# A change to a kernel

A Trainium2 kernel in Tile. Each change is traced through the code before it is run; then its result is given, and at the end why.

## The inputs

From the reference program:

~~~python
kernel_name = 'mk_prb_d2_jaxref_r8_6c70c0'
~~~

The reference program's inputs, by name, type and shape:

~~~text
L0_attn_x: float32 [16, 512, 128]
L0_attn_Wq: float32 [128, 128]
L0_attn_Wk: float32 [128, 128]
L0_attn_Wv: float32 [128, 128]
L0_attn_Wo: float32 [128, 128]
L0_ffn_router_w: float32 [8, 128]
L0_ffn_w_fc: float32 [8, 512, 128]
L0_ffn_w_proj: float32 [8, 128, 512]
L0_ffn_shared_fc: float32 [512, 128]
L0_ffn_shared_proj: float32 [128, 512]
L1_attn_spectral_basis: float32 [2, 512, 32]
L1_attn_W_qkv: float32 [384, 128]
L1_attn_W_out: float32 [128, 128]
L1_attn_a: float32 []
L1_attn_b: float32 []
L1_attn_dt: float32 []
L1_ffn_W_r: float32 [128, 128]
L1_ffn_W_k: float32 [128, 128]
L1_ffn_W_v: float32 [128, 128]
L1_ffn_mu_r: float32 [128]
L1_ffn_mu_k: float32 [128]
~~~

## The kernel

This version passes the check below. Parts that the changes do not touch are left out, as marked.

~~~python
from contextlib import ExitStack
import concourse.bass as bass
import concourse.tile as tile
# ... lines 4 to 32 stand in the diff
    for name, n in layout:
        out[name] = (at, at + n)
# ... lines 35 to 40 stand in the diff
    nc = tc.nc
    V, S, G = nc.vector, nc.scalar, nc.gpsimd
    fixed = ctx.enter_context(tc.tile_pool(name="fixed", bufs=1))
    p2 = ctx.enter_context(tc.tile_pool(name="p2", bufs=2))
    p3 = ctx.enter_context(tc.tile_pool(name="p3", bufs=3))
    tiny = ctx.enter_context(tc.tile_pool(name="tiny", bufs=2))
    ps_big = ctx.enter_context(tc.tile_pool(name="ps_big", bufs=2, space=bass.MemoryType.PSUM))
    ps_one = ctx.enter_context(tc.tile_pool(name="ps_one", bufs=4, space=bass.MemoryType.PSUM))
    def big(name):
        return ps_big.tile([P, 2, 512], F32, tag="big", name=name)
# ... lines 51 to 91 stand in the diff
    omk = fixed.tile([P, 1], F32, tag="omk", name="omk")
    V.tensor_scalar(omr, w_("mu_r"), -1.0, 1.0, ALU.mult, ALU.add)
    V.tensor_scalar(omk, w_("mu_k"), -1.0, 1.0, ALU.mult, ALU.add)
    alpha = fixed.tile([P, 1], F32, tag="alpha", name="alpha")
    rda = fixed.tile([P, 1], F32, tag="rda", name="rda")
    V.tensor_scalar_mul(alpha, w_("dt"), 1.0 / TAU)
    V.tensor_scalar(rda, alpha, w_("b"), 1.0, ALU.mult, ALU.add)
    V.reciprocal(rda, rda)
    V.tensor_mul(rda, rda, alpha)
    eps = fixed.tile([P, 1], F32, tag="eps", name="eps")
    V.memset(eps, LN_EPS)
    gate_bias = fixed.tile([P, 1], F32, tag="gate_bias", name="gate_bias")
# ... lines 104 to 113 stand in the diff
    for i in range(2):
        vs = fixed.tile([P, NT, 8, PAIR + 2], F32, tag=f"vstrips{i}", name=f"vstrips{i}")
        V.memset(vs, 1.0)
        vstrips.append(vs)
    states = []
    for i in range(NT - 1):
        st = fixed.tile([P, 8, 32], F32, tag=f"state{i}", name=f"state{i}")
        V.memset(st, 0.0)
        states.append(st)
    maxima = []
    for i in range(2):
        m = fixed.tile([P, NT, NG, 32], F32, tag=f"maxima{i}", name=f"maxima{i}")
        V.memset(m, 0.0)
        maxima.append(m)
    def layernorm_T(xs, xT, name):
        st = tiny.tile([P, NT, 6], F32, tag="ln_st", name=f"ln_st_{name}")
        mv = tiny.tile([P, NT, 2], F32, tag="ln_mv", name=f"ln_mv_{name}")
        for t in range(NT):
            V.bn_stats(st[:, t, :], xs[:, t, :])
            V.bn_aggr(mv[:, t, :], st[:, t, :])
# ... lines 134 to 140 stand in the diff
            )
        pt = one(f"ln_ps_{name}")
# ... lines 143 to 160 stand in the diff
        def first(o, values, largest):
            V.tensor_tensor(o, values, wide(largest), ALU.is_equal)
            V.tensor_tensor(o, o, rank, ALU.mult)
            row_max(top, o)
            V.tensor_tensor(o, o, wide(top), ALU.is_equal)
        row_max(mx, lg)
        V.tensor_tensor(pr, lg, wide(mx), ALU.subtract)
        S.activation(pr, pr, AF.Exp)
        V.tensor_reduce(sm.rearrange("p t o -> p (t o)"), pr, AX.X, ALU.add)
        V.reciprocal(sm, sm)
        V.tensor_tensor(pr, pr, wide(sm), ALU.mult)
        row_max(m1, pr)
        first(s1, pr, m1)
# ... lines 174 to 195 stand in the diff
            for i in range(2):
                t = 2 * tp + i
                nc.tensor.matmul(
                    pq[:, i, 0 : 3 * D], xnT[:, t * P : (t + 1) * P],
                    wqkv0.rearrange("p s d -> p (s d)"), start=True, stop=True,
                )
            ts_ = slice(2 * tp, 2 * tp + 2)
            by_cos = p2.tile([P, 2, 2 * D], F32, tag="by_cos", name=f"by_cos_{b}_{tp}", bufs=1)
            by_sin = p2.tile([P, 2, 2 * D], F32, tag="by_sin", name=f"by_sin_{b}_{tp}", bufs=1)
            qk = pq[:, :, 0 : 2 * D].rearrange("p t (n d) -> p t n d", d=4)
            for o, table in ((by_cos, cos), (by_sin, sin)):
                V.tensor_tensor(
                    o.rearrange("p t (n d) -> p t n d", d=4), qk,
                    table[:, ts_, :].unsqueeze(2).to_broadcast([P, 2, 2 * H * 2, 4]), ALU.mult,
                )
            v = pq[:, :, 2 * D : 3 * D]
# ... lines 212 to 218 stand in the diff
                return a.rearrange("p t (h two d) -> p (t h) two d", two=2, d=4)
            c, s, r = halves(by_cos), halves(by_sin), halves(qr[:, ts_, :])
# ... lines 221 to 227 stand in the diff
        yield
        pst = one(f"state_{b}")
        for t in range(NT - 1):
            nc.tensor.matmul(
                pst[:, 0 : 8 * (PAIR + 2)], qr[:, t, D : 2 * D],
                vs[:, t, :, :].rearrange("p s e -> p (s e)"),
                start=(t == 0), stop=(t == NT - 2), skip_group_check=True,
            )
            V.tensor_tensor(
                states[t][:, :, 0 : PAIR + 2],
                pst[:, 0 : 8 * (PAIR + 2)].rearrange("p (s e) -> p s e", e=PAIR + 2), blocks,
                ALU.mult,
            )
            yield
        pts = []
        for s in range(2):
            pt = one(f"qkT_ps_{b}_{s}")
            for t in range(NT):
                nc.tensor.transpose(
# ... lines 247 to 257 stand in the diff
        def scores(u, o):
            kT = kTs[2 * u + o]
            scs = [big(f"sc0_{b}_{u}_{o}_{pr}") for pr in range(2)]
            for t in range(NT):
                cols = slice(t * P, (t + 1) * P)
                for j in range(4):
                    rows = slice(32 * j, 32 * j + 32)
                    nc.tensor.matmul(
                        scs[j // 2][:, j % 2, cols], kT[rows, cols], qT[rows, cols],
                        start=True, stop=True,
                    )
            ams = []
            for pr, sc in enumerate(scs):
                am = p3.tile([P, 2, 512], F32, tag="probs", name=f"am_{b}_{u}_{o}_{pr}", bufs=4)
# ... lines 272 to 276 left out
                ams.append(am)
            return ams
        oTs = []
        for u in range(2):
            ams = scores(u, 0)
            yield
            po = one(f"o0_{b}_{u}")
            for t in range(1, NT):
                cols = slice(t * P, (t + 1) * P)
                nc.tensor.matmul(
                    po[:, cols],
                    states[t - 1][:, 4 * u : 4 * u + 4, :].rearrange("p j e -> p (j e)"),
                    qT[:, cols], start=(t == 1), stop=False, skip_group_check=True,
                )
            for o in range(2):
                for t in range(NT):
# ... lines 293 to 299 stand in the diff
                yield
# ... lines 301 to 311 stand in the diff
                t = 2 * tp + i
                for u in range(2):
                    c = (2 * i + u) * P
                    nc.tensor.transpose(ph[:, c : c + P], oTs[u][:, t * P : (t + 1) * P], ident)
            ho = ph.rearrange("p (s e) -> p s e", e=32)
            den = tiny.tile([P, 16, 2], F32, tag="den", name=f"den_{b}_{tp}")
            V.tensor_scalar_max(den, ho[:, :, PAIR : PAIR + 2], DEN_EPS)
            V.reciprocal(den, den)
            V.tensor_tensor(
                o[:, 2 * tp : 2 * tp + 2, :].rearrange("p t (s o d) -> p (t s) o d", o=2, d=DH),
                ho[:, :, 0:PAIR].rearrange("p s (o d) -> p s o d", d=DH),
# ... lines 323 to 375 stand in the diff
            return tiny.tile([P, n], F32, tag=f"gf_{tag}", name=f"gf_{tag}_{b}", bufs=1)
        rl, en, sc, cur, v, w, z, g = (new(x) for x in ("rl", "en", "sc", "cur", "v", "w", "z", "g"))
        V.reciprocal(rl, sums)
        V.tensor_mul(en, sums, rl)
        V.tensor_scalar_max(sc, en, 1e-6)
        V.reciprocal(cur, sc)
        V.tensor_mul(cur, cur, en)
        S.activation(g, en, AF.Tanh, bias=gate_bias, scale=5.0)
        V.tensor_scalar(g, g, 0.45, 0.55, ALU.mult, ALU.add)
        V.tensor_mul(cur, cur, g)
        V.tensor_scalar_mul(v, cur, w_("dt"))
        V.tensor_scalar(w, v, w_("a"), rda, ALU.add, ALU.mult)
# ... lines 388 to 394 left out
        V.scalar_tensor_tensor(v, z, w_("dt"), v, ALU.mult, ALU.add)
        V.tensor_scalar(v, v, 3.0, -3.0, ALU.min, ALU.max)
        V.tensor_mul(v, v, sc)
        S.activation(g, v, AF.Tanh, scale=0.5)
        V.tensor_scalar(g, g, 0.25, 0.75, ALU.mult, ALU.add)
        V.tensor_mul(z, en, g)
        V.tensor_scalar_add(z, z, 1e-8)
        V.reciprocal(z, z)
        V.tensor_mul(rl, rl, g)
        V.tensor_mul(rl, rl, z)
        return rl
    def chunked_attention(xT, b, put):
        vp = vpads[1]
        pv = one(f"v1_{b}")
        for t in range(NT):
            cols = slice(t * P, (t + 1) * P)
# ... lines 411 to 418 stand in the diff
            pq = one(f"q1_{b}_{u}")
# ... lines 420 to 426 stand in the diff
            nc.tensor.matmul(
                pk, wqk1[:, 2 + u, :, :].rearrange("p j e -> p (j e)"), xT, start=True, stop=True
# ... lines 429 to 435 stand in the diff
                kas.append(ka)
                yield
            mx = maxima[u]
            for o in range(2):
                for t in range(NT):
                    n = (t + 1) * P
                    for pr in range(2):
                        sc = big(f"sc1_{b}_{u}_{o}_{t}_{pr}")
                        for jj in range(2):
                            r = 32 * (2 * pr + jj)
                            nc.tensor.matmul(
                                sc[:, jj, 0:n], qa[r : r + KROWS, t * P : (t + 1) * P],
                                kas[o][r : r + KROWS, 0:n], start=True, stop=True,
                            )
                        V.tensor_reduce(
                            mx[:, t, 2 * pr : 2 * pr + 2, PAIR + o], sc[:, :, 0:n], AX.X, ALU.max
# ... lines 452 to 461 left out
        oTs = []
        qm, kas = yield from operands(0)
        for u in range(2):
            ahead = operands(u + 1) if u == 0 else iter(())
            got = None
            po = one(f"o1_{b}_{u}")
            def probabilities(o, kc, pr):
                n = T - kc * P
                sc = big(f"st1_{b}_{u}_{o}_{kc}_{pr}")
                for jj in range(2):
                    r = 32 * (2 * pr + jj)
                    nc.tensor.matmul(
                        sc[:, jj, 0:n], kas[o][r : r + KROWS, kc * P : (kc + 1) * P],
                        qm[r : r + KROWS, kc * P : T], start=True, stop=True,
                    )
                ex = p3.tile([P, 2, 512], F32, tag="probs", name=f"ex_{b}_{u}_{o}_{kc}_{pr}", bufs=4)
                S.activation(ex[:, :, 0:n], sc[:, :, 0:n], AF.Exp, scale=DH ** -0.5)
                return ex
            def by_values(ex, o, kc, pr):
# ... lines 481 to 487 stand in the diff
            before = []
            for o in range(2):
                for kc in range(NT):
                    exs = [(probabilities(o, kc, pr), o, kc, pr) for pr in range(2)]
                    for args in before:
                        by_values(*args)
                    before = exs
                    yield
                    for _ in range(2):
                        try:
                            next(ahead)
                        except StopIteration as done:
                            got = done.value or got
# ... lines 501 to 513 stand in the diff
                t = 2 * tp + i
                for u in range(2):
                    c = (2 * i + u) * P
                    nc.tensor.transpose(po[:, c : c + P], oTs[u][:, t * P : (t + 1) * P], ident)
            ho = po.rearrange("p (s e) -> p s e", e=32)
            ts_ = slice(2 * tp, 2 * tp + 2)
            V.tensor_copy(
                sums[:, ts_, :].rearrange("p t (s o) -> p (t s) o", o=2), ho[:, :, PAIR : PAIR + 2]
            )
            S.copy(o[:, ts_, :].rearrange("p t (s e) -> p (t s) e", e=PAIR), ho[:, :, 0:PAIR])
            yield
        fac = gate_factor(sums.rearrange("p t h -> p (t h)"), b)
# ... lines 526 to 532 stand in the diff
            m = p2.tile([P, T], F32, tag=tag, name=f"{tag}_{b}", bufs=1)
            V.tensor_scalar_mul(m, xp[:, 0:T], om)
            V.scalar_tensor_tensor(m, xp[:, 1 : T + 1], w_(mu), m, ALU.mult, ALU.add)
            mixed.append(m)
        xr, xk = mixed
        pk = one(f"cm_k_{b}")
        nc.tensor.matmul(pk, w_("wk"), xk, start=True, stop=True)
        kk = xk
        S.activation(kk, pk, AF.Relu)
        G.tensor_tensor(kk, kk, kk, ALU.mult)
        pr, pv = one(f"cm_r_{b}"), one(f"cm_v_{b}")
# ... lines 544 to 550 stand in the diff
            cols = slice(t * P, (t + 1) * P)
            nc.tensor.matmul(pv[:, cols], kk[:, cols], w_("wv"), start=True, stop=True)
# ... lines 553 to 584 stand in the diff
            nc.tensor.matmul(py[:, cols], oT[:, cols], w_("wo1"), start=True, stop=True)
        V.tensor_tensor(base, base, py, ALU.add)
# ... lines 587 to 598 stand in the diff
                running.remove(least)
def _constants():
    import numpy as np
    f = np.float32
    c = {}
    c["ident"] = np.eye(P, dtype=f)
    i = np.arange(P)
    c["causal"] = (i[None, :] >= i[:, None]).astype(f)
    e = np.arange(PAIR + 2)
    head = np.where(e < PAIR, e // DH, e - PAIR)[None, None, :] + 2 * np.arange(8)[None, :, None]
    row = (i // DH) % 4
    row = 8 * (row // 2) + 2 * (i // 32) + row % 2
    c["blocks"] = (head == row[:, None, None]).astype(f).reshape(P, -1)
    c["pick"] = ((i // DH) % 4 == np.arange(4)[:, None]).T.astype(f)
    aug_q, aug_k = np.zeros((4, 32, T), f), np.zeros((4, 32, 2, T), f)
    parity = np.zeros((4, 32, 2), f)
    for o in range(2):
        aug_k[:, PAIR + o, o] = 1.0
        parity[:, o * DH : (o + 1) * DH, o] = 1.0
    for t in range(NT):
        aug_q[:, PAIR + 2 + t, t * P : t * P + P // 2] = HIDDEN
        aug_k[:, PAIR + 2 + t, :, t * P + P // 2 : (t + 1) * P] = 1.0
    c["aug_q"], c["aug_k"] = aug_q.reshape(P, T), aug_k.reshape(P, 2 * T)
    c["parity"] = parity.reshape(P, 2)
    inv = (f(10000.0) ** (-np.arange(4, dtype=f) / f(4))).astype(f)
# ... lines 624 to 630 stand in the diff
    import concourse.bacc as bacc
    from concourse.bass_utils import run_bass_kernel_spmd
    x = np.asarray(inputs["L0_attn_x"])
    def given(name):
        return np.asarray(inputs[name])
    def column(name):
        return np.broadcast_to(given(name).reshape(-1, 1), (P, 1))
    wq, wk, wv = np.split(given("L1_attn_W_qkv"), 3, axis=0)
    padded = np.zeros((D, 2, H, 32), x.dtype)
    padded[:, 0, :, :DH] = wq.T.reshape(D, H, DH)
    padded[:, 1, :, :DH] = wk.T.reshape(D, H, DH)
    s = {
        "wqkv0": np.concatenate([given(f"L0_attn_W{n}").T for n in "qkv"], axis=1),
        "wo0": given("L0_attn_Wo").T,
        "router": given("L0_ffn_router_w").T,
# ... lines 646 to 657 left out
    w_fc = np.concatenate([given("L0_ffn_w_fc"), given("L0_ffn_shared_fc")[None]])
    w_proj = np.concatenate([given("L0_ffn_w_proj"), given("L0_ffn_shared_proj")[None]])
# ... lines 660 to 668 left out
    args = [
        nc.dram_tensor(k, v.shape, mybir.dt.from_np(v.dtype), kind="ExternalInput").ap()
        for k, v in arrays.items()
    ]
    args.append(nc.dram_tensor("out_0", (B, T, D), F32, kind="ExternalOutput").ap())
# ... lines 674 to 677 left out
~~~

## The check

Each version is built for the chip and then run in the instruction-level simulator with its race detector on. The run must end, and the outputs must be finite and agree with the reference within bounds. A version can fail by a data race, a semaphore race, a deadlock, NaN or inf, wrong values, a read of memory that it has not written, or a refusal by the build. The simulator fills memory that was never written with NaN and refuses most reads of bytes that still belong to an earlier tile. Tile gives a tile its slot at its first write; tiles of one tag take their slots in the order in which the code first writes them, while other ready work may be reordered; a deadlock over slots is found when the kernel is built.

## Change 1, to the kernel above

~~~diff
--- before.py
+++ after.py
@@ -4,29 +4,38 @@
 from concourse import mybir
 from concourse._compat import with_exitstack
 F32 = mybir.dt.float32
+I32 = mybir.dt.int32
+U32 = mybir.dt.uint32
 AF = mybir.ActivationFunctionType
 ALU = mybir.AluOpType
 AX = mybir.AxisListType
 P = 128
 B, T, D = 16, 512, 128
 NT = T // P
+E, FF = 8, 512
+NF = FF // P
 H, DH = 16, 8
 NG = 4
-E, FF = 8, 512
-NF = FF // P
 LN_EPS = 1e-5
 DEN_EPS = 1e-6
+GS = 4
+GT = GS * NT
+QUAD = 4
+SLOT_TILES = -(-((2 * GT * P + E * (P - 1)) // P) // QUAD) * QUAD
 TAU = 12.5
 HIDDEN = -(2.0 ** 100)
 PAIR = 2 * DH
 KROWS = PAIR + 2 + 4
+VPAD = (H - 1) * (PAIR + 2) + 32
 _SMALL = (
     ("wqkv0", 3 * D), ("wo0", D), ("router", E), ("wqk1", 2 * NG * P), ("wv1", D), ("wo1", D),
     ("wr", D), ("wk", D), ("wv", D), ("mu_r", 1), ("mu_k", 1), ("a", 1), ("b", 1), ("dt", 1),
 )
+_STAYS = ("wo0", "router", "wv1", "wo1", "wr", "wk", "wv", "mu_r", "mu_k", "a", "b", "dt")
 _CONST = (
     ("ident", P), ("causal", P), ("blocks", 8 * (PAIR + 2)), ("pick", 4), ("aug_q", T), ("aug_k", 2 * T), ("parity", 2),
-    ("cos", NT * 4), ("sin", NT * 4), ("rank", NT * E),
+    ("cos", NT * 4), ("sin", NT * 4), ("rank", E),
+    ("upper", P), ("ones", P), ("tile", SLOT_TILES),
 )
 def _columns(layout):
     at, out = 0, {}
@@ -35,6 +44,7 @@
         at += n
     return out, at
 _SMALL_AT, _SMALL_N = _columns(_SMALL)
+_STAYS_AT, _STAYS_N = _columns([(name, n) for name, n in _SMALL if name in _STAYS])
 _CONST_AT, _CONST_N = _columns(_CONST)
 @with_exitstack
 def two_layers(ctx: ExitStack, tc: tile.TileContext, x, small, const, w_fc, w_proj, out):
@@ -51,41 +61,50 @@
     def one(name):
         return ps_one.tile([P, 512], F32, tag="one", name=name)
     const_sb = fixed.tile([P, _CONST_N], F32, tag="const", name="const_sb")
-    small_sb = fixed.tile([P, _SMALL_N], F32, tag="small", name="small_sb")
-    wfc = fixed.tile([P, E + 1, FF], F32, tag="wfc", name="wfc")
-    wpj = fixed.tile([P, E + 1, NF, D], F32, tag="wpj", name="wpj")
-    def load_x(b):
-        xs = p3.tile([P, NT, D], F32, tag="xs", name=f"xs_{b}", bufs=4)
+    small_sb = fixed.tile([P, _STAYS_N], F32, tag="small", name="small_sb")
+    wfc_s = fixed.tile([P, FF], F32, tag="wfc_s", name="wfc_s")
+    wpj_s = fixed.tile([P, NF, D], F32, tag="wpj_s", name="wpj_s")
+    memory = ctx.enter_context(tc.tile_pool(name="memory", bufs=1, space=bass.MemoryType.DRAM))
+    def load_x(b, tag, bufs):
+        xs = p2.tile([P, NT, D], F32, tag=tag, name=f"{tag}_{b}", bufs=bufs)
         nc.sync.dma_start(xs, x[b].rearrange("(t p) d -> p t d", p=P))
         return xs
-    xs = {0: load_x(0)}
+    xs = {}
+    x_in = {b: load_x(b, "x_in", 2) for b in range(2)}
     nc.scalar.dma_start(const_sb, const)
-    nc.sync.dma_start(small_sb, small)
-    for e in (E, *range(E)):
-        nc.sync.dma_start(wfc[:, e, :], w_fc[:, e, :])
-        nc.sync.dma_start(wpj[:, e, :, :], w_proj[:, e, :, :])
+    raw = {}
+    for name in ("wqkv0", "wqk1"):
+        lo, hi = _SMALL_AT[name]
+        raw[name] = p3.tile([P, 1024], F32, tag="probs", name=f"raw_{name}", bufs=4)
+        nc.sync.dma_start(raw[name][:, 0 : hi - lo], small[:, lo:hi])
+    for names in (_STAYS[:2], _STAYS[2:]):
+        (lo, _), (_, hi) = _SMALL_AT[names[0]], _SMALL_AT[names[-1]]
+        (slo, _), (_, shi) = _STAYS_AT[names[0]], _STAYS_AT[names[-1]]
+        nc.sync.dma_start(small_sb[:, slo:shi], small[:, lo:hi])
+    nc.sync.dma_start(wfc_s, w_fc[:, E, :])
+    nc.sync.dma_start(wpj_s, w_proj[:, E, :, :])
     def c_(name):
         lo, hi = _CONST_AT[name]
         return const_sb[:, lo:hi]
     def w_(name):
-        lo, hi = _SMALL_AT[name]
+        lo, hi = _STAYS_AT[name]
         return small_sb[:, lo:hi]
     ident, causal = c_("ident"), c_("causal")
     blocks = c_("blocks").rearrange("p (s e) -> p s e", e=PAIR + 2)
     wqkv0 = fixed.tile([P, 3, D], F32, tag="wqkv0", name="wqkv0")
-    given0 = w_("wqkv0").rearrange("p (s u j e) -> p s u j e", s=3, u=2, j=4)
+    given0 = raw["wqkv0"][:, 0 : 3 * D].rearrange("p (s u j e) -> p s u j e", s=3, u=2, j=4)
     for s in range(2):
         V.tensor_copy(
             wqkv0[:, s, :].rearrange("p (j u e) -> p u j e", u=2, j=4), given0[:, s, :, :, :]
         )
-    V.tensor_copy(wqkv0[:, 2, :], w_("wqkv0")[:, 2 * D : 3 * D])
-    rank = c_("rank").rearrange("p (t e) -> p t e", e=E)
+    V.tensor_copy(wqkv0[:, 2, :], raw["wqkv0"][:, 2 * D : 3 * D])
+    rank = c_("rank").unsqueeze(1).to_broadcast([P, GT, E])
     cos = c_("cos").rearrange("p (t d) -> p t d", d=4)
     sin = c_("sin").rearrange("p (t d) -> p t d", d=4)
     aug_k = c_("aug_k").rearrange("p (o t) -> p o t", o=2)
     wqk1 = fixed.tile([P, 4, 4, 32], F32, tag="wqk1", name="wqk1")
     V.memset(wqk1, 0.0)
-    given1 = w_("wqk1").rearrange("p (su j o e) -> p su j o e", su=4, j=4, o=2)
+    given1 = raw["wqk1"].rearrange("p (su j o e) -> p su j o e", su=4, j=4, o=2)
     for o in range(2):
         V.tensor_copy(wqk1[:, :, :, o * DH : (o + 1) * DH], given1[:, :, :, o, 0:DH])
     omr = fixed.tile([P, 1], F32, tag="omr", name="omr")
@@ -104,10 +123,14 @@
     V.memset(gate_bias, -2.5)
     vpads = []
     for i in range(2):
-        vp = fixed.tile([P, NT, H, 32], F32, tag=f"vpad{i}", name=f"vpad{i}")
+        vp = fixed.tile([P, NT, VPAD], F32, tag=f"vpad{i}", name=f"vpad{i}")
         G.memset(vp, 0.0)
         vpads.append(vp)
-    for vp in vpads:
+    def by_head(vp):
+        return vp[:, :, 0 : H * (PAIR + 2)].rearrange("p t (h e) -> p t h e", e=PAIR + 2)
+    def strip(vp, t, head):
+        return vp[:, t, head * (PAIR + 2) : head * (PAIR + 2) + 32]
+    for vp in map(by_head, vpads):
         for o in range(2):
             G.memset(vp[:, :, o::2, PAIR + o : PAIR + o + 1], 1.0)
     vstrips = []
@@ -134,7 +157,7 @@
         rstd = tiny.tile([P, NT], F32, tag="ln_rstd", name=f"ln_rstd_{name}")
         S.activation(rstd, mv[:, :, 1], AF.Sqrt, bias=eps, scale=1.0)
         V.reciprocal(rstd, rstd)
-        xn = p2.tile([P, NT, D], F32, tag="xn", name=f"xn_{name}", bufs=1)
+        xn = p2.tile([P, NT, D], F32, tag="xn", name=f"xn_{name}", bufs=GS + 1)
         for t in range(NT):
             V.tensor_scalar(
                 xn[:, t, :], xs[:, t, :], mv[:, t, 0:1], rstd[:, t : t + 1], ALU.subtract, ALU.mult
@@ -143,18 +166,15 @@
         for t in range(NT):
             nc.tensor.transpose(pt[:, t * P : (t + 1) * P], xn[:, t, :], ident)
         S.copy(xT, pt)
-    def route(xnT, b):
-        pl = one(f"rt_ps_{b}")
-        lg = pl[:, 0 : NT * E].rearrange("p (t e) -> p t e", e=E)
-        for t in range(NT):
-            nc.tensor.matmul(
-                lg[:, t, :], xnT[:, t * P : (t + 1) * P], w_("router"), start=True, stop=True
-            )
+        return xn
+    def route(lg, g):
         def new(tag, n=E):
-            return tiny.tile([P, NT, n], F32, tag=f"rt_{tag}", name=f"rt_{tag}_{b}")
+            return tiny.tile([P, GT, n], F32, tag=f"rt_{tag}", name=f"rt_{tag}_{g}", bufs=1)
+        def kept(tag):
+            return tiny.tile([P, GT, 1], F32, tag=f"rt_{tag}", name=f"rt_{tag}_{g}", bufs=2)
         def wide(a):
-            return a.to_broadcast([P, NT, E])
-        mx, sm, m1, m2, top = new("mx", 1), new("sm", 1), new("m1", 1), new("m2", 1), new("top", 1)
+            return a.to_broadcast([P, GT, E])
+        mx, sm, top, m1, m2 = new("mx", 1), new("sm", 1), new("top", 1), kept("m1"), kept("m2")
         pr, s1, s2, p_2 = new("pr"), new("s1"), new("s2"), new("p2")
         def row_max(o, i):
             V.tensor_reduce(o.rearrange("p t o -> p (t o)"), i, AX.X, ALU.max)
@@ -174,22 +194,83 @@
         V.scalar_tensor_tensor(p_2, s1, -2.0, pr, ALU.mult, ALU.add)
         row_max(m2, p_2)
         first(s2, p_2, m2)
-        V.tensor_tensor(m1, m1, m2, ALU.add)
-        V.tensor_scalar_max(m1, m1, 1e-9)
-        V.reciprocal(m1, m1)
-        V.tensor_tensor(s1, s1, s2, ALU.add)
-        V.tensor_tensor(s1, s1, pr, ALU.mult)
-        V.tensor_tensor(s1, s1, wide(m1), ALU.mult)
-        return s1
-    def tokens_to_heads(o, tag, name):
+        V.tensor_tensor(sm, m1, m2, ALU.add)
+        V.tensor_scalar_max(sm, sm, 1e-9)
+        V.reciprocal(sm, sm)
+        V.tensor_tensor(m1, m1, sm, ALU.mult)
+        V.tensor_tensor(m2, m2, sm, ALU.mult)
+        return s1, s2, m1, m2
+    def places(s1, s2, g):
+        def new(tag, shape, dtype=F32, bufs=1):
+            return tiny.tile(shape, dtype, tag=f"pl_{tag}", name=f"pl_{tag}_{g}", bufs=bufs)
+        both = new("both", [P, GT, E])
+        V.tensor_tensor(both, s1, s2, ALU.add)
+        pc = one(f"pl_ps_{g}")
+        n = GT * E
+        flat = both.rearrange("p t e -> p (t e)")
+        nc.tensor.matmul(pc[:, 0:n], c_("upper"), flat, start=True, stop=True)
+        nc.tensor.matmul(pc[:, n : 2 * n], c_("ones"), flat, start=True, stop=True)
+        above = pc[:, 0:n].rearrange("p (t e) -> p t e", e=E)
+        here = pc[:, n : 2 * n].rearrange("p (t e) -> p t e", e=E)
+        sums = [new(f"sum{i}", [P, 2 * GT, E]) for i in range(2)]
+        for a in sums:
+            V.memset(a[:, 0:GT, :], 0.0)
+        V.tensor_copy(sums[0][:, GT:, :], here)
+        step, at = 1, 0
+        while step < GT:
+            a, o = sums[at], sums[1 - at]
+            V.tensor_tensor(o[:, GT:, :], a[:, GT:, :], a[:, GT - step : 2 * GT - step, :], ALU.add)
+            step, at = 2 * step, 1 - at
+        upto = sums[at]
+        tiles = [new(f"tiles{i}", [P, 2 * E]) for i in range(3)]
+        for a in tiles:
+            V.memset(a[:, 0:E], 0.0)
+        own = tiles[2][:, E:]
+        V.tensor_scalar(
+            own, upto[:, 2 * GT - 1, :], 1.0 / P, (P / 2 - 0.5) / P, ALU.mult, ALU.add
+        )
+        V.tensor_scalar_add(own, own, 2.0 ** 23)
+        V.tensor_scalar_add(own, own, -(2.0 ** 23))
+        a, step, k = tiles[2], 1, 0
+        while step < E:
+            o = tiles[k]
+            V.tensor_tensor(o[:, E:], a[:, E:], a[:, E - step : 2 * E - step], ALU.add)
+            a, step, k = o, 2 * step, 1 - k
+        ends = a[:, E:]
+        base = new("base", [P, E])
+        V.tensor_tensor(base, ends, own, ALU.subtract)
+        V.tensor_scalar_mul(base, base, float(P))
+        pos = new("pos", [P, GT, E])
+        V.tensor_tensor(pos, above, upto[:, GT - 1 : 2 * GT - 1, :], ALU.add)
+        V.tensor_tensor(pos, pos, base.unsqueeze(1).to_broadcast([P, GT, E]), ALU.add)
+        slots = []
+        for i, s in enumerate((s1, s2)):
+            V.tensor_tensor(s, s, pos, ALU.mult)
+            f = new("slotf", [P, GT])
+            V.tensor_reduce(f, s, AX.X, ALU.add)
+            slot = new(f"slot{i}", [P, GT], U32, bufs=2)
+            V.tensor_copy(slot, f)
+            slots.append(slot)
+        ef = new("ef", [1, SLOT_TILES])
+        V.memset(ef, 0.0)
+        for e in range(E):
+            V.scalar_tensor_tensor(
+                ef, c_("tile")[0:1, :], ends[0:1, e : e + 1], ef, ALU.is_ge, ALU.add
+            )
+        V.tensor_scalar_min(ef, ef, E - 1.0)
+        expert = new("expert", [1, SLOT_TILES], I32, bufs=2)
+        V.tensor_copy(expert, ef)
+        return slots, expert
+    def tokens_to_heads(o, name):
         pt = one(f"oh_{name}")
         for t in range(NT):
             nc.tensor.transpose(pt[:, t * P : (t + 1) * P], o[:, t, :], ident)
-        oT = p2.tile([P, T], F32, tag=tag, name=f"oT_{name}", bufs=1)
+        oT = p2.tile([P, T], F32, tag="o", name=f"oT_{name}", bufs=4)
         S.copy(oT, pt)
         return oT
     def linear_attention(xnT, b, put):
         vp, vs = vpads[0], vstrips[b % 2]
+        vh = by_head(vp)
         qr = p2.tile([P, NT, 2 * D], F32, tag="qr", name=f"qr_{b}", bufs=1)
         for tp in range(NT // 2):
             pq = big(f"qkv_{b}_{tp}")
@@ -212,7 +293,7 @@
             S.copy(vs[:, ts_, :, 0:PAIR], v.rearrange("p t (s e) -> p t s e", e=PAIR))
             for o in range(2):
                 S.copy(
-                    vp[:, ts_, o::2, o * DH : (o + 1) * DH],
+                    vh[:, ts_, o::2, o * DH : (o + 1) * DH],
                     v.rearrange("p t (s o d) -> p t s o d", o=2, d=DH)[:, :, :, o, :],
                 )
             def halves(a):
@@ -221,7 +302,7 @@
             G.tensor_tensor(r[:, :, 0, :], c[:, :, 0, :], s[:, :, 1, :], ALU.subtract)
             G.tensor_tensor(r[:, :, 1, :], s[:, :, 0, :], c[:, :, 1, :], ALU.add)
             yield
-        ex = p2.tile([P, NT, 2 * D], F32, tag="phi", name=f"phi_{b}", bufs=1)
+        ex = p2.tile([P, NT, 2 * D], F32, tag="hid", name=f"phi_{b}", bufs=4)
         V.tensor_scalar_min(ex, qr, 0.0)
         S.activation(ex, ex, AF.Exp)
         V.scalar_tensor_tensor(qr, qr, 0.0, ex, ALU.max, ALU.add)
@@ -247,11 +328,11 @@
                     pt[:, t * P : (t + 1) * P], qr[:, t, s * D : (s + 1) * D], ident
                 )
             pts.append(pt)
-        qT = p2.tile([P, T], F32, tag="q0T", name=f"q0T_{b}", bufs=1)
+        qT = p2.tile([P, T], F32, tag="qT", name=f"q0T_{b}", bufs=3)
         S.copy(qT, pts[0])
         kTs = []
         for r in range(4):
-            kT = p2.tile([P, T], F32, tag=f"k0T{r}", name=f"k0T_{b}_{r}", bufs=1)
+            kT = p2.tile([P, T], F32, tag="kT", name=f"k0T_{b}_{r}", bufs=6)
             S.activation(kT, pts[1], AF.Copy, scale=c_("pick")[:, r : r + 1])
             kTs.append(kT)
         yield
@@ -293,7 +374,7 @@
                     cols = slice(t * P, (t + 1) * P)
                     for j in range(4):
                         nc.tensor.matmul(
-                            po[32 * j : 32 * j + 32, cols], vp[:, t, 8 * u + 2 * j + o, :],
+                            po[32 * j : 32 * j + 32, cols], strip(vp, t, 8 * u + 2 * j + o),
                             ams[j // 2][:, j % 2, cols], start=False, stop=(o == 1),
                             skip_group_check=True,
                         )
@@ -301,11 +382,11 @@
                 if o == 0:
                     ams = scores(u, 1)
                     yield
-            oT = p2.tile([P, T], F32, tag="oTs0", name=f"oTs0_{b}_{u}", bufs=2)
+            oT = p2.tile([P, T], F32, tag="oTs", name=f"oTs0_{b}_{u}", bufs=4)
             S.copy(oT, po)
             oTs.append(oT)
             yield
-        o = p2.tile([P, NT, D], F32, tag="o0", name=f"o0n_{b}", bufs=1)
+        o = p2.tile([P, NT, D], F32, tag="o", name=f"o0n_{b}", bufs=4)
         for tp in range(NT // 2):
             ph = one(f"ho_a0_{b}_{tp}")
             for i in range(2):
@@ -323,53 +404,173 @@
                 den.unsqueeze(3).to_broadcast([P, 16, 2, DH]), ALU.mult,
             )
             yield
-        put(tokens_to_heads(o, "oT0", f"a0_{b}"))
-    def mixture(xs, xnT, oT, comb, b):
-        def hidden(h, e, fp):
-            ph = big(f"h_ps_{b}_{e}_{fp}")
+        put(tokens_to_heads(o, f"a0_{b}"))
+    def shared_expert(b, xnT, oT):
+        xs[b] = load_x(b, "xs", 2 * GS - 1)
+        hs = [
+            p2.tile([P, 2, T], F32, tag="hid", name=f"h_{b}_{fp}", bufs=4) for fp in range(2)
+        ]
+        for fp in range(2):
+            ph = big(f"h_ps_{b}_{fp}")
             for i in range(2):
                 f = 2 * fp + i
                 nc.tensor.matmul(
-                    ph[:, i, :], wfc[:, e, f * P : (f + 1) * P], xnT, start=True, stop=True
-                )
-            hf = h[:, 2 * fp : 2 * fp + 2, :]
+                    ph[:, i, :], wfc_s[:, f * P : (f + 1) * P], xnT, start=True, stop=True
+                )
+            hf = hs[fp]
             S.activation(hf, ph, AF.Relu)
             (V if fp else G).tensor_tensor(hf, hf, hf, ALU.mult)
-        def project(h, py, e, t):
+            yield
+        py = one(f"y_{b}").rearrange("p (t d) -> p t d", d=D)
+        for t in range(NT):
             cols = slice(t * P, (t + 1) * P)
-            if e == E:
-                nc.tensor.matmul(py[:, t, :], oT[:, cols], w_("wo0"), start=True, stop=False)
+            nc.tensor.matmul(py[:, t, :], oT[:, cols], w_("wo0"), start=True, stop=False)
             for f in range(NF):
                 nc.tensor.matmul(
-                    py[:, t, :], h[:, f, cols], wpj[:, e, f, :],
-                    start=(f == 0 and e != E), stop=(f == NF - 1),
-                )
-        def gather(py, e):
-            if e == E:
-                V.tensor_tensor(xs, py, xs, ALU.add)
-                return
+                    py[:, t, :], hs[f // 2][:, f % 2, cols], wpj_s[:, f, :], start=False, stop=(f == NF - 1)
+                )
+            yield
+        V.tensor_tensor(xs[b], py, xs[b], ALU.add)
+    rows_in, rows_out, routed = {}, {}, {}
+    def dispatch(g):
+        lg = tiny.tile([P, GT, E], F32, tag="lg", name=f"lg_{g}", bufs=1)
+        xns = []
+        for k in range(GS):
+            b = g * GS + k
+            if b not in x_in:
+                x_in[b] = load_x(b, "x_in", 2)
+            xnTs[b] = p2.tile([P, T], F32, tag="xnT", name=f"xnT_{b}", bufs=2 * GS - 1)
+            xns.append(layernorm_T(x_in.pop(b), xnTs[b], f"0_{b}"))
+            pl = one(f"rt_ps_{b}")
             for t in range(NT):
+                nc.tensor.matmul(
+                    pl[:, t * E : (t + 1) * E], xnTs[b][:, t * P : (t + 1) * P], w_("router"),
+                    start=True, stop=True,
+                )
+            S.copy(
+                lg[:, k * NT : (k + 1) * NT, :].rearrange("p t e -> p (t e)"), pl[:, 0 : NT * E]
+            )
+            yield
+        s1, s2, share1, share2 = route(lg, g)
+        yield
+        slots, expert = places(s1, s2, g)
+        yield
+        rows = memory.tile([SLOT_TILES * P, D], F32, tag=f"rows{g}", name=f"rows_{g}")
+        sent = []
+        for k in range(GS):
+            for t in range(NT):
+                for slot in slots:
+                    i = nc.gpsimd.indirect_dma_start(
+                        out=rows[:, :],
+                        out_offset=bass.IndirectOffsetOnAxis(
+                            ap=slot[:, k * NT + t : k * NT + t + 1], axis=0
+                        ),
+                        in_=xns[k][:, t, :], in_offset=None,
+                    ).ins
+                    for before in sent:
+                        tc.declare_no_dep(i, before, reason="the slots differ")
+                    sent.append(i)
+            yield
+        rows_in[g] = (rows, sent)
+        routed[g] = (slots, (share1, share2), expert)
+    def after(i, others):
+        for o in others:
+            tc.add_manual_dep(
+                i, o.name,
+                mybir.DependencyInfo(mybir.DependencyClass.Sync, mybir.DependencyReason.DATA),
+                reason="any of them may have written the rows",
+            )
+    def slot_tiles(g):
+        rows, sent = rows_in.pop(g)
+        expert = routed[g][2]
+        results = memory.tile([SLOT_TILES * P, D], F32, tag=f"results{g}", name=f"results_{g}")
+        def fetch_rows(q):
+            xg = p2.tile([P, QUAD, D], F32, tag="xg", name=f"xg_{g}_{q}")
+            i = nc.sync.dma_start(
+                xg, rows[q * QUAD * P : (q + 1) * QUAD * P, :].rearrange("(i p) d -> p i d", p=P)
+            )
+            after(i.ins, sent)
+            return xg
+        def fetch_weights(n):
+            e = nc.sync.value_load(expert[0:1, n : n + 1], min_val=0, max_val=E - 1)
+            wf = p2.tile([P, FF], F32, tag="wf", name=f"wf_{g}_{n}", bufs=4)
+            nc.sync.dma_start(wf, w_fc[:, bass.ds(e, 1), :].rearrange("p o f -> p (o f)"))
+            wp = p2.tile([P, NF, D], F32, tag="wp", name=f"wp_{g}_{n}", bufs=4)
+            nc.sync.dma_start(
+                wp, w_proj[:, bass.ds(e, 1), :, :].rearrange("p o f d -> p (o f) d")
+            )
+            return wf, wp
+        def columns(xg, q):
+            pt = one(f"xgT_ps_{g}_{q}")
+            for i in range(QUAD):
+                nc.tensor.transpose(pt[:, i * P : (i + 1) * P], xg[:, i, :], ident)
+            xgT = p2.tile([P, QUAD * P], F32, tag="xgT", name=f"xgT_{g}_{q}")
+            S.copy(xgT, pt)
+            return xgT
+        def hidden(xgT, ws, q, pair):
+            ph = big(f"hg_ps_{g}_{q}_{pair}")
+            for ii in range(2):
+                i = 2 * pair + ii
+                for f in range(NF):
+                    nc.tensor.matmul(
+                        ph[:, ii, f * P : (f + 1) * P], ws[ii][0][:, f * P : (f + 1) * P],
+                        xgT[:, i * P : (i + 1) * P], start=True, stop=True,
+                    )
+            h = p2.tile([P, 2, FF], F32, tag="hid", name=f"hg_{g}_{q}_{pair}", bufs=4)
+            S.activation(h, ph, AF.Relu)
+            (V if pair else G).tensor_tensor(h, h, h, ALU.mult)
+            return h
+        def project(h, ws, py, pair):
+            for ii in range(2):
+                i = 2 * pair + ii
+                for f in range(NF):
+                    nc.tensor.matmul(
+                        py[:, i * P : (i + 1) * P], h[:, ii, f * P : (f + 1) * P],
+                        ws[ii][1][:, f, :], start=(f == 0), stop=(f == NF - 1),
+                    )
+        def give(py, q):
+            y = p2.tile([P, QUAD, D], F32, tag="yg", name=f"yg_{g}_{q}", bufs=1)
+            S.copy(y.rearrange("p i d -> p (i d)"), py)
+            nc.sync.dma_start(
+                results[q * QUAD * P : (q + 1) * QUAD * P, :].rearrange("(i p) d -> p i d", p=P), y
+            )
+        before = None
+        for q in range(SLOT_TILES // QUAD):
+            xgT = columns(fetch_rows(q), q)
+            yield
+            py = one(f"yg_ps_{g}_{q}")
+            for pair in range(2):
+                ws = [fetch_weights(q * QUAD + 2 * pair + ii) for ii in range(2)]
+                h = hidden(xgT, ws, q, pair)
+                yield
+                if before is not None:
+                    project(*before[:4])
+                    if before[3] == 1:
+                        give(before[2], before[4])
+                    yield
+                before = (h, ws, py, pair, q)
+        project(*before[:4])
+        give(before[2], before[4])
+        rows_out[g] = results
+        yield
+    def combine(b):
+        g, k = divmod(b, GS)
+        slots, shares, _ = routed[g]
+        for j in range(2):
+            y = p2.tile([P, NT, D], F32, tag="back", name=f"back_{b}_{j}", bufs=2)
+            for t in range(NT):
+                n = k * NT + t
+                nc.gpsimd.indirect_dma_start(
+                    out=y[:, t, :], out_offset=None, in_=rows_out[g][:, :],
+                    in_offset=bass.IndirectOffsetOnAxis(ap=slots[j][:, n : n + 1], axis=0),
+                )
+            for t in range(NT):
+                n = k * NT + t
                 V.scalar_tensor_tensor(
-                    xs[:, t, :], py[:, t, :], comb[:, t, e : e + 1], xs[:, t, :],
+                    xs[b][:, t, :], y[:, t, :], shares[j][:, n, :], xs[b][:, t, :],
                     ALU.mult, ALU.add,
                 )
-        before = None
-        for e in (E, *range(E), None):
-            if e is not None:
-                h = p2.tile([P, NF, T], F32, tag="h", name=f"h_{b}_{e}")
-            if before is not None:
-                py = one(f"y_{b}_{before[1]}").rearrange("p (t d) -> p t d", d=D)
-            for half in range(2):
-                if e is not None:
-                    hidden(h, e, half)
-                    yield
-                if before is not None:
-                    for t in (2 * half, 2 * half + 1):
-                        project(before[0], py, before[1], t)
-                        yield
-            if before is not None:
-                gather(py, before[1])
-            before = (h, e)
+            yield
     def gate_factor(sums, b):
         n = NT * H
         def new(tag):
@@ -411,8 +612,8 @@
             nc.tensor.matmul(pv[:, cols], xT[:, cols], w_("wv1"), start=True, stop=True)
         for o in range(2):
             S.copy(
-                vp.rearrange("p t (s o) e -> p (t s) o e", o=2)[:, :, o, o * DH : (o + 1) * DH],
-                pv.rearrange("p (s o d) -> p s o d", o=2, d=DH)[:, :, o, :],
+                by_head(vp)[:, :, o::2, o * DH : (o + 1) * DH],
+                pv.rearrange("p (t s o d) -> p t s o d", t=NT, o=2, d=DH)[:, :, :, o, :],
             )
         yield
         def operands(u):
@@ -420,7 +621,7 @@
             nc.tensor.matmul(
                 pq, wqk1[:, u, :, :].rearrange("p j e -> p (j e)"), xT, start=True, stop=True
             )
-            qa = p2.tile([P, T], F32, tag="qa", name=f"qa_{b}_{u}")
+            qa = p2.tile([P, T], F32, tag="qT", name=f"qa_{b}_{u}", bufs=3)
             V.tensor_tensor(qa, pq, c_("aug_q"), ALU.add)
             yield
             pk = one(f"k1_{b}_{u}")
@@ -429,7 +630,7 @@
             )
             kas = []
             for o in range(2):
-                ka = p2.tile([P, T], F32, tag=f"ka{o}", name=f"ka_{b}_{u}_{o}")
+                ka = p2.tile([P, T], F32, tag="kT", name=f"ka_{b}_{u}_{o}", bufs=6)
                 V.scalar_tensor_tensor(
                     ka, pk, c_("parity")[:, o : o + 1], aug_k[:, o, :], ALU.mult, ALU.add
                 )
@@ -481,7 +682,7 @@
                 for jj in range(2):
                     j = 2 * pr + jj
                     nc.tensor.matmul(
-                        po[32 * j : 32 * j + 32, kc * P : T], vp[:, kc, 8 * u + 2 * j + o, :],
+                        po[32 * j : 32 * j + 32, kc * P : T], strip(vp, kc, 8 * u + 2 * j + o),
                         ex[:, jj, 0 : T - kc * P], start=(o == 0 and kc == 0),
                         stop=(o == 1 and kc == NT - 1), skip_group_check=True,
                     )
@@ -501,13 +702,15 @@
                         yield
             for args in before:
                 by_values(*args)
-            oT = p2.tile([P, T], F32, tag="oTs1", name=f"oTs1_{b}_{u}", bufs=2)
+            oT = p2.tile([P, T], F32, tag="oTs", name=f"oTs1_{b}_{u}", bufs=4)
             S.copy(oT, po)
             oTs.append(oT)
             if u == 0:
                 qm, kas = got or (yield from ahead)
+        put(oTs)
+    def gated(oTs, b):
         sums = tiny.tile([P, NT, H], F32, tag="sums", name=f"sums_{b}")
-        o = p2.tile([P, NT, D], F32, tag="o1", name=f"o1n_{b}", bufs=1)
+        o = p2.tile([P, NT, D], F32, tag="o", name=f"o1n_{b}", bufs=4)
         for tp in range(NT // 2):
             po = one(f"ho_a1_{b}_{tp}")
             for i in range(2):
@@ -526,7 +729,7 @@
         ov = o.rearrange("p t (h d) -> p (t h) d", d=DH)
         G.tensor_tensor(ov, ov, fac.unsqueeze(2).to_broadcast([P, NT * H, DH]), ALU.mult)
         yield
-        put(tokens_to_heads(o, "oT1", f"a1_{b}"))
+        return tokens_to_heads(o, f"a1_{b}")
     def channel_mix(x1, xp, b):
         mixed = []
         for tag, mu, om in (("xr", "mu_r", omr), ("xk", "mu_k", omk)):
@@ -544,7 +747,7 @@
         for t in range(NT):
             cols = slice(t * P, (t + 1) * P)
             nc.tensor.matmul(pr[:, cols], xr[:, cols], w_("wr"), start=True, stop=True)
-        rr = p2.tile([P, T], F32, tag="rr", name=f"rr_{b}", bufs=1)
+        rr = p2.tile([P, T], F32, tag="rr", name=f"rr_{b}", bufs=2)
         S.activation(rr, pr, AF.Tanh, scale=0.5)
         G.tensor_scalar(rr, rr, 0.5, 0.5, ALU.mult, ALU.add)
         for t in range(NT):
@@ -553,32 +756,9 @@
         V.tensor_tensor(rr, rr, pv, ALU.mult)
         G.tensor_tensor(rr, rr, x1.rearrange("p t d -> p (t d)"), ALU.add)
         return rr
-    ready = {}
-    def layer0_attention(b):
-        if b + 1 < B:
-            xs[b + 1] = load_x(b + 1)
-        xnT = p2.tile([P, T], F32, tag="xnT", name=f"xnT_{b}")
-        layernorm_T(xs[b], xnT, f"0_{b}")
-        yield
-        comb = route(xnT, b)
-        yield
-        yield from linear_attention(
-            xnT, b, lambda oT: ready.update({(0, b): (xs[b], xnT, oT, comb)})
-        )
-    def layer0_mixture(b):
-        yield from mixture(*ready.pop((0, b)), b)
-    def layer1(b):
-        x1 = xs.pop(b)
-        xp = p2.tile([P, T + 1], F32, tag="xp", name=f"xp_{b}", bufs=1)
-        G.memset(xp[:, 0:1], 0.0)
-        layernorm_T(x1, xp[:, 1 : T + 1], f"1_{b}")
-        yield
-        base = channel_mix(x1, xp, b)
-        yield
-        yield from chunked_attention(
-            xp[:, 1 : T + 1], b, lambda oT: ready.update({(1, b): oT})
-        )
-        oT = ready.pop((1, b))
+    xnTs, ready = {}, {}
+    def tail(oTs, base, b):
+        oT = yield from gated(oTs, b)
         py = one(f"y1_{b}")
         for t in range(NT):
             cols = slice(t * P, (t + 1) * P)
@@ -587,12 +767,52 @@
         nc.sync.dma_start(
             out[b].rearrange("(t p) d -> p t d", p=P), base.rearrange("p (t d) -> p t d", d=D)
         )
-    parts = (layer0_attention, layer0_mixture, layer1)
-    steps = {part: 40 for part in parts}
-    for i in range(B + len(parts) - 1):
-        running = [[part, part(i - k), 0] for k, part in enumerate(parts) if 0 <= i - k < B]
+        yield
+    def beside(main, behind):
+        for _ in main:
+            yield
+            for k in list(behind):
+                if next(k, k) is k:
+                    behind.remove(k)
+    def layer0(g):
+        behind = []
+        def attention():
+            for b in range(g * GS, (g + 1) * GS):
+                yield from linear_attention(xnTs[b], b, lambda oT: ready.update({(0, b): oT}))
+                behind.append(shared_expert(b, xnTs.pop(b), ready.pop((0, b))))
+        yield from beside(attention(), behind)
+        for k in behind:
+            yield from k
+    def layer1(g):
+        behind = []
+        def heads():
+            for b in range(g * GS, (g + 1) * GS):
+                yield from combine(b)
+                x1 = xs.pop(b)
+                xp = p2.tile([P, T + 1], F32, tag="xp", name=f"xp_{b}", bufs=1)
+                G.memset(xp[:, 0:1], 0.0)
+                layernorm_T(x1, xp[:, 1 : T + 1], f"1_{b}")
+                yield
+                base = channel_mix(x1, xp, b)
+                yield
+                yield from chunked_attention(
+                    xp[:, 1 : T + 1], b, lambda oTs: ready.update({(1, b): oTs})
+                )
+                behind.append(tail(ready.pop((1, b)), base, b))
+        yield from beside(heads(), behind)
+        for k in behind:
+            yield from k
+    groups = B // GS
+    parts = {"dispatch": dispatch, "layer0": layer0, "slots": slot_tiles, "layer1": layer1}
+    steps = {"dispatch": 10, "layer0": 4 * 18, "slots": 5 * SLOT_TILES // QUAD, "layer1": 4 * 48}
+    late = {"dispatch": 0.5}
+    for _ in dispatch(0):
+        pass
+    for i in range(groups + 1):
+        stage = (("layer1", i - 1), ("layer0", i), ("slots", i), ("dispatch", i + 1))
+        running = [[k, parts[k](g), 0] for k, g in stage if 0 <= g < groups]
         while running:
-            least = min(running, key=lambda r: r[2] / steps[r[0]])
+            least = min(running, key=lambda r: late.get(r[0], 0) + r[2] / steps[r[0]])
             least[2] += 1
             if next(least[1], least) is least:
                 steps[least[0]] = least[2]
@@ -624,7 +844,10 @@
     ang = (np.arange(T, dtype=f)[:, None] * inv[None, :]).astype(f)
     for name, fn in (("cos", np.cos), ("sin", np.sin)):
         c[name] = fn(ang).astype(f).reshape(NT, P, 4).transpose(1, 0, 2).reshape(P, NT * 4)
-    c["rank"] = np.tile(np.arange(E, 0, -1, dtype=f), (P, NT))
+    c["rank"] = np.tile(np.arange(E, 0, -1, dtype=f), (P, 1))
+    c["upper"] = (i[None, :] > i[:, None]).astype(f)
+    c["ones"] = np.ones((P, P), f)
+    c["tile"] = np.tile(np.arange(SLOT_TILES, dtype=f), (P, 1))
     return np.concatenate([c[name] for name, _ in _CONST], axis=1)
 def kernel(**inputs):
     import numpy as np
~~~

### Trace

1. The diff in order.
- Constants: `GS = 4`, `GT = 16`, `SLOT_TILES`, `VPAD`; `rank` narrows, and `upper`, `ones`, `tile` are added.
- Loads: expert weights no longer stay in SBUF, only `wfc_s`/`wpj_s`; raw `wqkv0`/`wqk1` land in tag `probs`; a DRAM pool `memory` appears.
- `vpad` becomes [P, 4, 302] with overlapping strips.
- `layernorm_T` uses `xn` with 5 slots; `route` works on 16 token tiles; `places` is new.
- Tags merge: `o`, `oTs`, `qT`, `kT`, `hid`.
- `shared_expert`, `dispatch`, `slot_tiles`, `combine` replace `mixture`.
- `gated`, `tail`, `beside` and the outer loop are new.

2. Do the small weight slices land under the right names? `_STAYS[:2]` is `wo0`, `router`, adjacent in `_SMALL`. `_STAYS[2:]` runs `wv1` to `dt`, also adjacent there. The widths agree, 136 and 645 columns. `raw["wqk1"]` takes 2·4·128 = 1024 columns, the full tile; `raw["wqkv0"]` fills 384 and only 384 are read. Closed.

3. Do overlapping strips read out of bounds or spoil results? `VPAD` = 15·18 + 32 = 302. Head 0 reads 0..31, head 7 reads 126..157, head 15 reads 270..301. The whole tile gets `G.memset(vp, 0.0)`, so every byte is written. Columns 18..31 of a strip hold the next head's values and fill output rows 18..31 of each 32-row block. Later reads take `ho[:, :, 0:PAIR]` and `PAIR : PAIR + 2` only. Finite and unused, so this closes.

4. Slot arithmetic. 5112 // 128 = 39, rounded up to a multiple of four gives 40 tiles. In `places`, `upper[k, m]` is 1 for m > k, so its matmul counts earlier tokens in the tile. The scan takes steps 1, 2, 4, 8 and ends in `sums[0]`; column GT-1 is zero, so the prefix is exclusive. Rounding: n = 0 gives 0.496 to 0, n = 1 gives 0.504 to 1, n = 128 gives 1.496 to 1. That is a ceiling. The expert scan goes `tiles[2]` to `tiles[0]`, `tiles[1]`, `tiles[0]`, leaving `own` intact. `expert` counts ends at or below the tile number and is clipped to 7. The numbers are right.

5. Routing shares. `m1` and `m2` are the two chosen probabilities and are divided by their clipped sum, matching the removed mask times `pr` over the sum. `both` is read from `s1`, `s2` before `V.tensor_tensor(s, s, pos, ALU.mult)` overwrites them. Closed.

6. Are the scatters ordered with the row loads? The 32 DMAs of a group are declared independent of each other, and their slots differ. `after(i.ins, sent)` gives every fetch a Sync dependency on all 32. The Trainium skill on DMA says the same queue does not order dependent DMAs and the completion semaphore does; these edges supply it. `results` is written in ten disjoint ranges, and its gathers carry Tile's dependencies. No race.

7. PSUM. Tag `big` takes 2·2 banks and `one` takes 4, eight in all. In `places` two single matmuls share one bank, 128 columns each; nothing accumulates, and a `first_mm` clears bits and not data, as the Trainium skill on PSUM says. `project` completes each column group before the next starts. Closed.

8. Slot cycles. `hid` has four slots: phi needs no later one, h0 needs h1's request, and hg's projection needs none. Long `one` holders (po of both layers, yg, y_b) need no further `one`. Kept `rt_m1` of group 2 needs `combine(3)`, which needs no `xn`; with offset 0.5 the route is issued around 0.9 and `combine(3)` around 0.75 by the stated estimates. No cycle appears.

9. Space in bytes.
- Fixed: 9120 + 3136 + 4096 + 3584 + 9664 + 4608 + 3072 + 4096 + 192 = 41568.
- p2: x_in 4096, xs 14336, xn 10240, xnT 14336, qr 4096, by_cos/by_sin 4096, hid 16384, qT 6144, kT 12288, oTs 8192, o 8192, xg 4096, wf 8192, wp 8192, xgT 4096, yg 2048, back 4096, xr/xk 4096, rr 4096, xp 2080: 143392. `probs` adds 16384.
- Tiny: about 10240.

The total is 211584 against about 208 KiB. It fits by about 1,200 bytes; tiles on left-out lines cannot be counted.

10. Who writes the `rows` bytes that `fetch_rows` reads? `rows` has 40·128 = 5120 rows. Each group scatters 2·16·128 = 4096 rows. No memset or DMA clears the rest; the only writers are the indirect DMAs. With at most 39 tiles used, tile 39 is never written, and 1024 rows in all remain unwritten in every group. At q = 9 `fetch_rows` loads rows 4608..5119, tile 39 among them. Earlier quads also load the padding behind each expert's last token.

11. Where do those rows go? They pass into `xg`, then `nc.tensor.transpose(pt[:, i * P : (i + 1) * P], xg[:, i, :], ident)`, Relu, square, projection and `results`. If the transpose only moves data, a padding token spoils only its own column and its own result row, and `combine` never gathers such a row. If it is computed as a product with `ident`, NaN times zero spreads to every token of a partly filled tile. Either way the load reads DRAM that this kernel never wrote, which the simulator is said to fill with NaN.

12. Weighing: indices, races, banks and slots close, and space closes narrowly. The riskiest access is the load of `rows`, whose 1024 padding rows per group have no writer on any schedule. The forecast is a failure as a read of never-written memory, with a pass still possible if DRAM padding is tolerated because no gather reaches it.

Verdict before the run: it reads memory that it has not written, or goes out of bounds (chance of passing: 42 in 100).

### Result

The version produced NaN or inf.

~~~text
NonfiniteError: rows_0_351 has 2432 nan elements, 3.7109375%
~~~

## Trying a fix

Step 10 found it: 2432 NaN elements at 128 per row are 19 padding rows, and 3.7109375% makes the total 65536, one 512-row `fetch_rows` load from `rows_0`. A repair must write every row before the scatters; only then does each padding row have a writer.

~~~diff
--- before.py
+++ after.py
@@ -84,4 +84,16 @@
     nc.sync.dma_start(wfc_s, w_fc[:, E, :])
     nc.sync.dma_start(wpj_s, w_proj[:, E, :, :])
+    blank = p3.tile([P, QUAD, D], F32, tag="probs", name="blank", bufs=4)
+    V.memset(blank, 0.0)
+    cleared = {}
+    for g in range(B // GS):
+        rows = memory.tile([SLOT_TILES * P, D], F32, tag=f"rows{g}", name=f"rows_{g}")
+        fills = [
+            nc.sync.dma_start(
+                rows[q * QUAD * P : (q + 1) * QUAD * P, :].rearrange("(i p) d -> p i d", p=P), blank
+            ).ins
+            for q in range(SLOT_TILES // QUAD)
+        ]
+        cleared[g] = (rows, fills)
     def c_(name):
         lo, hi = _CONST_AT[name]
@@ -456,5 +468,5 @@
         slots, expert = places(s1, s2, g)
         yield
-        rows = memory.tile([SLOT_TILES * P, D], F32, tag=f"rows{g}", name=f"rows_{g}")
+        rows, fills = cleared.pop(g)
         sent = []
         for k in range(GS):
@@ -468,4 +480,5 @@
                         in_=xns[k][:, t, :], in_offset=None,
                     ).ins
+                    after(i, fills)
                     for before in sent:
                         tc.declare_no_dep(i, before, reason="the slots differ")
~~~

Ten fills per group write all 5120 rows, and `after(i, fills)` makes each scatter wait for them, so no zero lands over a token. A fetch waits for the scatters and so for the fills. `blank` borrows a `probs` slot, adding no slot to the space. The risk is a second fault in the expert loop or the gathers, which the first run had not been shown to pass. Chance of passing: 77 in 100.

The patched version passed the check.

The run confirms that clearing `rows` cures the fault, in the simulator; the patched version was not run on a chip. "must write every row before the scatters" is too strong: padding rows need a writer before their load, but which they are is known only at run time. The patch gives up a `probs` slot until all forty fills, ten for each of the four groups, have read `blank`. Whether `after(i, fills)` is needed beside Tile's own dependencies was not tested alone.

## Why change 1 failed

The check's rule decides the case: memory that was never written holds NaN, and a load of it fails even if no gather uses the result. Before the change there was no padded buffer: `mixture` ran each expert over all tokens of `xnT`, which `layernorm_T` had written in full.

On a chip the padding would hold arbitrary old bytes. `combine` gathers only token slots, so harm needs a NaN or inf in one padding row to reach others in `nc.tensor.transpose`, a matmul against identity in the Trainium skill's TensorE page. Whether it crosses is unclear and was not run.

The trace in hindsight. The forecast was right in its cause; the run reports it as NaN found. Steps 10 and 11 decided it, and they hold. The load reported is an earlier quad than q = 9, since that one holds tile 39, at least 128 unwritten rows. The result settles step 12's doubt whether padding is tolerated. It leaves step 11's doubt about the transpose open. Step 8 rested on estimated progress, step 9 in part on left-out lines; the patched version keeps both arrangements, apart from `blank` in a `probs` slot, and passed.

To carry over. When a change scatters rows into a DRAM buffer padded to whole tiles and later loads whole tiles, count the rows written against the rows loaded and find who writes the padding, even if no gather uses those rows.
